# A change to a kernel

A Trainium2 kernel in Tile for eight cores. Each change is traced through the code before it is run; then its result is given, and at the end why.

## The inputs

From the reference program:

~~~python
kernel_name = 'mk_macaron_d1_jaxref_r4_eac462'
~~~

The reference program's inputs, by name, type and shape, before any split over the cores:

~~~text
L0_attn_x: bfloat16 [16, 512, 256]
L0_attn_c_attn_w: bfloat16 [768, 256]
L0_attn_c_attn_b: bfloat16 [768]
L0_attn_q2l_w: bfloat16 [32, 16]
L0_attn_q2l_b: bfloat16 [32]
L0_attn_kv2l_w: bfloat16 [32, 16]
L0_attn_kv2l_b: bfloat16 [32]
L0_attn_l2o_w: bfloat16 [16, 32]
L0_attn_l2o_b: bfloat16 [16]
L0_attn_wqk_w: bfloat16 [32, 32]
L0_attn_wqk_b: bfloat16 [32]
L0_attn_cproj_w: bfloat16 [256, 256]
L0_attn_cproj_b: bfloat16 [256]
L0_ffn_wg: bfloat16 [64, 256]
L0_ffn_shared_w1: bfloat16 [1536, 256]
L0_ffn_shared_w2: bfloat16 [256, 768]
L0_ffn_expert_w1: bfloat16 [64, 1536, 256]
L0_ffn_expert_w2: bfloat16 [64, 256, 768]
~~~

## The kernel

This version passes the check below. Parts that the changes do not touch are left out, as marked.

~~~python
from contextlib import ExitStack, contextmanager
from itertools import chain
import numpy as np
import concourse.bass as bass
from concourse import mybir
from concourse.kernels.custom_comms import mesh
G8 = [list(range(8))]
A = mybir.AluOpType
AF = mybir.ActivationFunctionType
AX = mybir.AxisListType
BF, FH, F32, I32 = mybir.dt.bfloat16, mybir.dt.float16, mybir.dt.float32, mybir.dt.int32
CAP = 160
SC = 32 ** -0.5
NROW = 10240
PIECES = []
for _h in range(2):
    _e, _k = 4 * _h, 5 * _h
    PIECES += [(_k, _e, 0, 128, 0), (_k + 1, _e, 128, 32, 0), (_k + 1, _e + 1, 0, 32, 32), (_k + 1, _e + 1, 32, 64, 64),
               (_k + 2, _e + 1, 96, 64, 0), (_k + 2, _e + 2, 0, 64, 64), (_k + 3, _e + 2, 64, 64, 0),
               (_k + 3, _e + 2, 128, 32, 64), (_k + 3, _e + 3, 0, 32, 96), (_k + 4, _e + 3, 32, 128, 0)]
CHUNKS = [(0, 3), (3, 5), (5, 7), (7, 8), (8, 10)]
def input_shard_spec():
    s = ("core_a", "core_b", "hbm")
    return {"L0_ffn_expert_w1": (s, None, None), "L0_ffn_expert_w2": (s, None, None)}
def _consts():
# ... lines 26 to 34 left out
    E = np.zeros((32, 512), np.float16)
# ... lines 36 to 53 left out
    def row(slot, r):
        for k0, k1 in CHUNKS:
            if slot < k1 * 128:
                return k0 * 1024 + r * (k1 - k0) * 128 + slot - k0 * 128
# ... lines 58 to 61 left out
        for k0, _ in CHUNKS:
# ... lines 63 to 65 left out
    c["rowc"] = np.tile(NROW - rb, (128, 1)).astype(np.float32)
    c["rthr"] = np.tile(thr, (128, 1)).astype(np.float32)
    c["rjmp"] = np.tile(jmp, (128, 1)).astype(np.float32)
    c["iota"] = np.tile(np.arange(512), (128, 1)).astype(np.float16)
    k = np.arange(10)
    c["rvec"] = ((k[None] * 128 + p[:, None]) % 160).astype(np.float32)
    T = np.arange(64)
# ... lines 73 to 76 left out
def kernel(tc, ins, outs):
# ... lines 78 to 82 left out
    V, S, P_ = nc.vector, nc.scalar, nc.gpsimd
    const = tc.sbuf_pool(name="const", bufs=1)
    with const as cp, ExitStack() as es:
        sp = es.enter_context(tc.sbuf_pool(name="sp0", bufs=1))
        cb = es.enter_context(tc.sbuf_pool(name="cb0", bufs=1, reuse_waits="tile"))
        wps = ExitStack()
        wp = wps.enter_context(tc.sbuf_pool(name="wprep", bufs=1, reuse_waits="tile"))
        PP, T = {}, {}
        def use(a, b=None, s=None, v=None):
            T.update(A=a, B=b or a, S=s or a, V=v or b or a)
        @contextmanager
        def banks(name, **bufs):
            with tc.psum_pool(name=name, bufs=1, reuse_waits="tile") as pool:
                PP.update(pool=pool, bufs=bufs)
                yield
        def bank(kind, dt=F32):
            t = T[kind]
            return PP["pool"].tile([128, 512 if dt == F32 else 1024], dt, name="ps", tag=t, bufs=PP["bufs"][t])
        def psA():
            return bank("A"), bank("A")
        def psB(dt=F32):
            return bank("B", dt)
        X = cp.tile([128, 8, 256], F32, name="X")
        xv = i["x"].rearrange("(u r) (l p) c -> p r u l c", r=8, p=128)
        wgT = cp.tile([128, 2, 64], BF, name="wgT")
        C = {}
        CONST = _consts()
        WP = ("E", "mqk", "m16", "m32", "E16")
        def load_consts(pool, names, dt, nm, q):
            npdt = np.float32 if dt == F32 else np.float16
            w = sum(CONST[n].shape[1] for n in names)
            pk = np.zeros((128, w), npdt)
            t = pool.tile([128, w], dt, name="c_" + nm)
            o = 0
            for n in names:
                h, k = CONST[n].shape
                pk[:h, o:o + k] = CONST[n]
                C[n] = t[0:h, o:o + k]
                o += k
            q.dma_start(out=t[:], in_=nc.inline_tensor(pk, name="k_" + nm)[:, :])
        idf = cp.tile([128, 128], F32, name="idf")
        P_.memset(idf[:], 0.0)
        P_.affine_select(idf[:], idf[:], [[-1, 128]], A.not_equal, 1.0, base=0, channel_multiplier=1)
        idb = cp.tile([128, 128], BF, name="idb")
        V.tensor_copy(idb[:], idf[:])
        idh = cp.tile([128, 128], FH, name="idh")
        V.tensor_copy(idh[:], idf[:])
        C["identf"], C["ident"] = idf[:], idh[:]
        Xb = [wp.tile([128, 8, 256], BF, name="Xb")]
        wgn = cp.tile([64, 256], BF, name="wgn")
# ... lines 133 to 137 left out
        sw1 = cp.tile([128, 2, 1536], BF, name="sw1")
        sw2 = cp.tile([128, 6, 256], BF, name="sw2")
        cpT = cp.tile([128, 2, 256], BF, name="cpT")
        w1T = cp.tile([128, 8, 2, 1536], BF, name="w1T")
        w2T = cp.tile([128, 8, 6, 256], BF, name="w2T")
        def load_weights():
            nc.sync.dma_start_transpose(sw1[:], i["shared_w1"][:, :])
            nc.sync.dma_start_transpose(sw2[:], i["shared_w2"][:, :])
            nc.sync.dma_start_transpose(cpT[:], i["cproj_w"][:, :])
            for e in range(8):
                nc.sync.dma_start_transpose(w1T[:, e], i["expert_w1"][e])
                nc.sync.dma_start_transpose(w2T[:, e], i["expert_w2"][e])
        nh = cp.tile([128, 16], F32, name="nh")
        V.memset(nh[:], -0.5)
        def layernorm(pool, xs, n, name):
            st = pool.tile([128, n, 6], F32, name="st" + name, bufs=2)
            mv = pool.tile([128, n, 2], F32, name="mv" + name, bufs=2)
            for l in range(n):
                V.bn_stats(st[:, l, :], xs(l))
                V.bn_aggr(mv[:, l, :], st[:, l, :])
            V.tensor_scalar(mv[:, :, 1], mv[:, :, 1], 1e-5, None, A.add)
            P_.tensor_tensor(mv[:, :, 1], mv[:, :, 1], nh[:, 0:n], A.pow)
            return mv
        grpf = cp.tile([128, 8], F32, name="grpf")
# ... lines 162 to 167 left out
        xnd = [nc.dram_tensor(f"xnd{u}", [512, 256], FH) for u in range(2)]
        xall = nc.dram_tensor("xall", [8192, 256], FH)
        yall = [nc.dram_tensor(f"yall{z}", [NROW + 128, 256], FH) for z in range(2)]
        ones = cp.tile([128, 128], FH, name="ones")
        P_.memset(ones[:], 1.0)
        on64 = cp.tile([64, 64], F32, name="on64")
        P_.memset(on64[:], 1.0)
        ngt = [cp.tile([1, 4], I32, name=f"ng{z}") for z in range(2)]
        ngf = [cp.tile([1, 1], F32, name=f"ngf{z}") for z in range(2)]
        neg1 = cp.tile([128, 128], BF, name="neg1")
        P_.memset(neg1[:], -1.0)
        cmask = cp.tile([128, 768], BF, name="cmask")
# ... lines 180 to 182 left out
        V1 = [cp.tile([128, 4, 16, 17], BF, name=f"V1{j}") for j in range(2)]
        for j in range(2):
            P_.memset(V1[j][:, :, :, 16:17], 1.0)
        kxf = cp.tile([1, 1], F32, name="kxf")
        LATE = 2
        def xr(z, u, l):
            return X[:, u * 4 + l, :]
        def route_half(z, u, rp, xnT, Gm, send, gates=True, early=None):
            mv = layernorm(rp, (lambda l: Xb[0][:, u * 4 + l, :]) if z == 0 else (lambda l: xr(z, u, l)), 4, "f")
            xn = rp.tile([128, 4, 256], F32, name="xn")
            for l in range(4):
                V.tensor_scalar(xn[:, l, :], Xb[0][:, u * 4 + l, :] if z == 0 else xr(z, u, l), mv[:, l, 0:1], mv[:, l, 1:2], A.subtract, A.mult)
            if z == 1 and gates:
                xnh = rp.tile([128, 4, 256], FH, name="xnh")
# ... lines 197 to 202 left out
            xlT = rp.tile([128, 2, 512], FH, name="xlT")
# ... lines 204 to 216 left out
            lg = rp.tile([128, 4, 64], F32, name="lg")
            m8 = rp.tile([128, 4, 8], F32, name="m8")
# ... lines 219 to 221 left out
            ex = rp.tile([128, 4, 64], F32, name="ex")
            mk = rp.tile([128, 4, 64], F32, name="mk")
# ... lines 224 to 226 left out
            zs = rp.tile([128, 4, 2], F32, name="zs")
# ... lines 228 to 238 left out
        cpb = cp.tile([1, 256], BF, name="cpb")
        Wq = cp.tile([128, 2, 2, 512], FH, name="Wq")
        Wk = cp.tile([128, 2, 2, 512], FH, name="Wk")
        Wv = cp.tile([128, 2, 256], FH, name="Wv")
        BDw = cp.tile([128, 128], FH, name="BDw")
        bq = cp.tile([128, 8], F32, name="bq")
        bk = cp.tile([128, 8], F32, name="bk")
        bw = cp.tile([128, 1], F32, name="bw")
        yb = cp.tile([128, 2], F32, name="yb")
        def fold_loads(wp):
# ... lines 249 to 251 left out
            w.cw = wp.tile([128, 6, 256], BF, name="cw")
            nc.sync.dma_start(out=w.cw[:], in_=i["c_attn_w"].rearrange("(j p) c -> p j c", p=128))
            w.cb = wp.tile([128, 6], BF, name="cb")
            nc.sync.dma_start(out=w.cb[:], in_=i["c_attn_b"].rearrange("(j p) -> p j", p=128))
            w.raw = {}
            for n, src, shape in (("q2", i["q2l_w"][:, :], (32, 16)), ("kv2", i["kv2l_w"][:, :], (32, 16)),
                                  ("wqk", i["wqk_w"][:, :], (32, 32)), ("l2o", i["l2o_w"].rearrange("o l -> l o"), (32, 16))):
                w.raw[n] = wp.tile(list(shape), BF, name="r0" + n)
                nc.sync.dma_start(out=w.raw[n][:], in_=src)
            w.bcol = {}
            for n, ln in (("q2l_b", 32), ("kv2l_b", 32), ("wqk_b", 32), ("l2o_b", 16)):
                w.bcol[n] = wp.tile([ln, 1], BF, name="b" + n)
# ... lines 264 to 266 left out
        def fold_weights(w):
            wp, cw, cb, bcol = w.pool, w.cw, w.cb, w.bcol
            def rep(n):
                h, k = w.raw[n].shape
                r = wp.tile([h, 128 // k, k], BF, name="r1" + n)
                V.tensor_copy(r[:], w.raw[n][:].unsqueeze(1).to_broadcast([h, 128 // k, k]))
                return r[:].rearrange("l a d -> l (a d)")
            q2, kv2, wqk, l2oT = rep("q2"), rep("kv2"), rep("wqk"), rep("l2o")
            def blockdiag(lhsT, rhs, mask, n, w):
                ps = psB()
                mm(ps[:, :w], lhsT, rhs, start=True, stop=True)
                t = wp.tile([128, w], FH, name="bd" + n)
                k = mask.shape[1]
                V.tensor_tensor(t[:].rearrange("p (a b) -> p a b", b=k), ps[:, :w].rearrange("p (a b) -> p a b", b=k),
                                mask.unsqueeze(1).to_broadcast([128, w // k, k]), A.mult)
                return t
# ... lines 283 to 315 left out
        def swiglu(out, t, x1, x2):
            S.activation(t, x2, AF.Silu)
            V.tensor_tensor(out, x1, t, A.mult)
        def shared(z, u, sp, xnT, dst):
            act = sp.tile([128, 6, 512], FH, name="sact")
            for f in range(6):
                ps = psA()
                for v in (1, 0):
                    for cc in range(2):
                        mm(ps[v][:], sw1[:, cc, (f + 6 * v) * 128:(f + 6 * v) * 128 + 128], xnT[:, cc, :], start=cc == 0, stop=cc == 1)
                sl = sp.tile([128, 512], FH, name="sl", bufs=2)
                swiglu(act[:, f, :], sl[:], ps[0][:], ps[1][:])
                yield
            for l in range(4):
                ps = psB()
                for f in range(6):
                    mm(ps[:, 0:256], act[:, f, l * 128:l * 128 + 128], sw2[:, f, :], start=f == 0, stop=f == 5)
                V.scalar_tensor_tensor(dst(l), ps[:, 0:256], 0.5, xr(z, u, l), A.mult, A.add)
                yield
        def invert(z, rp, Ga, r):
            U = len(Ga)
            nt, ngr = 32 * U, 4 * U
            Gv = [g.rearrange("p r (l e) -> p r l e", e=64) for g in Ga]
            Go = rp.tile([128, 8, nt], FH, name="Go")
            for u in range(U):
                V.tensor_copy(Go[:, :, u * 32:u * 32 + 32].rearrange("p e (r l) -> p r l e", l=4), Gv[u][:, :, :, bass.ds(pid * 8, 8)])
            Mo = rp.tile([128, 8, nt], FH, name="Mo")
            V.tensor_scalar(Mo[:].rearrange("p e t -> p (e t)"), Go[:].rearrange("p e t -> p (e t)"), 0.0, None, A.is_gt)
            Xr = rp.tile([nt, 8, 260], FH, name="Xr")
# ... lines 345 to 357 left out
            bs = rp.tile([nt, 2, 8], F32, name="bs")
# ... lines 359 to 361 left out
            oh = rp.tile([nt, 8, CAP], FH, name="oh", tag="oh")
            oh2 = rp.tile([nt, 8, CAP], FH, name="oh2", tag="oh2")
# ... lines 364 to 369 left out
            cols = rp.tile([128, 10, 3], F32, name="cols")
            pcn = rp.tile([128, 10], F32, name="pcn")
            for k in range(10):
# ... lines 373 to 377 left out
                rr = rp.tile([128, 1], F32, name="rr", bufs=2)
                V.tensor_tensor(rr[:], C["rvec"][:, k:k + 1], ps[:, 256:257], A.subtract)
                jk = rp.tile([128, 128], FH, name="jk", bufs=2)
                V.tensor_scalar(jk[:], ps[:, 0:128], rr[:], 0.0, A.is_le, A.add, accum_out=pcn[:, k:k + 1])
                jk2 = rp.tile([128, 128], FH, name="jk2", bufs=2)
                V.scalar_tensor_tensor(jk2[:], C["iota"][:, 0:128], pcn[:, k:k + 1], ps[:, 128:256], A.is_equal, A.mult, accum_out=r.wsl[:, k:k + 1])
                tk = rp.tile([128, 1], F32, name="tk", bufs=2)
# ... lines 385 to 388 left out
            for u in range(U):
                for h in range(4):
                    Ma = rp.tile([128, 8, 64], FH, name="Ma", bufs=2)
                    V.tensor_scalar(Ma[:].rearrange("p (r l) e -> p r (l e)", r=2), Ga[u][:, h * 2:h * 2 + 2, :], 0.0, None, A.is_gt)
                    for t in range(8):
                        T = u * 32 + h * 8 + t
                        mm(ps[0:64, T:T + 1], Ma[:, t, :], ones[:, 0:1], start=True, stop=True)
            yield
            cnt = rp.tile([64, nt], F32, name="cnt")
            V.tensor_copy(cnt[:], ps[0:64, 0:nt])
            cum = rp.tile([64, nt], F32, name="cum")
            V.tensor_tensor_scan(cum[:], on64[:, 0:nt], cnt[:], 0.0, A.mult, A.add)
            full = rp.tile([64, ngr], FH, name="full")
# ... lines 402 to 405 left out
            need = rp.tile([1, 8], F32, name="need")
# ... lines 407 to 411 left out
            r.Mg = Mg = r.pool.tile([128, ngr, 64], FH, name="Mg")
            for u in range(U):
                V.tensor_scalar(Mg[:, u * 4:u * 4 + 4, :].unsqueeze(2), Ga[u].rearrange("p (j s) f -> p j s f", s=2)[:, :, bass.ds(pid // 4, 1), bass.ds(pid % 4 * 64, 64)], 0.0, None, A.is_gt)
            r.bse = bse = r.pool.tile([64, ngr], F32, name="bse")
# ... lines 416 to 418 left out
        def rows(z, rp, r):
            Mg, bse = r.Mg, r.bse
            n = Mg.shape[1]
            if n == 4:
                t = rp.tile([128, 4, 256], F32, name="rt")
                pg, v1, hi, kk_ = [t[:, j, :].rearrange("p (g e) -> p g e", g=n) for j in range(4)]
            else:
                t = [cb.tile([128, 2, 512], F32, name="rt", tag="yc", bufs=2) for _ in range(2)]
                pg, v1, hi, kk_ = [t[j // 2][:, j % 2, :].rearrange("p (g e) -> p g e", g=n) for j in range(4)]
            k8 = rp.tile([128, n, 8], F32, name="k8")
            Db = rp.tile([64, n, 64], FH, name="Db", tag="esl", bufs=2)
            V.tensor_tensor(Db[:], C["ident"][0:64, 0:64].unsqueeze(1).to_broadcast([64, n, 64]), bse[:].unsqueeze(2).to_broadcast([64, n, 64]), A.mult)
            ps = psB()
            mm(ps[:, 0:n * 64], C["triX"], Mg[:].rearrange("p g e -> p (g e)"), start=True, stop=False)
            mm(ps[:, 0:n * 64], ones[0:64, :], Db[:].rearrange("p g e -> p (g e)"), start=False, stop=True)
            S.copy(pg, ps[:, 0:n * 64].rearrange("p (g e) -> p g e", g=n))
            yield
            V.scalar_tensor_tensor(v1, pg, float(CAP), Mg[:], A.is_lt, A.mult)
            yield
            V.tensor_tensor(hi, pg, C["rthr"].unsqueeze(1).to_broadcast([128, n, 64]), A.is_ge)
            yield
            V.tensor_tensor(hi, hi, C["rjmp"].unsqueeze(1).to_broadcast([128, n, 64]), A.mult)
            yield
            V.tensor_tensor(kk_, C["rowc"].unsqueeze(1).to_broadcast([128, n, 64]), pg, A.subtract)
            yield
            V.tensor_tensor(kk_, kk_, hi, A.subtract)
            yield
            V.tensor_tensor(kk_, kk_, v1, A.mult)
            yield
            for g in range(n):
                V.max(k8[:, g, :], kk_[:, g, :])
            V.tensor_scalar(r.rows[:, 0:n].rearrange("p g k -> p (g k)"), k8[:].rearrange("p g k -> p (g k)"), -1.0, float(NROW), A.mult, A.add)
            if z == 1:
                kf = rp.tile([128, 2], FH, name="kf")
                V.tensor_scalar(kf[:], k8[:, 2:4, LATE], 0.0, None, A.is_gt)
                ps = psB()
                mm(ps[0:1, 0:2], ones[:, 0:1], kf[:], start=True, stop=True)
                V.tensor_reduce(kxf[:], ps[0:1, 0:2], AX.X, A.add)
                V.tensor_scalar(ngt[1][:, 1:2], kxf[:], 0.5, None, A.is_gt)
        def experts(z, fp, r, tags=("c", "d"), fill="d", flags=lambda: None, other=None):
            xgT = fp.tile([128, 2, 1280], FH, name="xgT")
            xgs = {}
            def norm(k0, n):
                mv = layernorm(fp, lambda l: xgs[k0 + l][:], n, f"g{n}")
                for l in range(n):
                    xh = fp.tile([128, 256], FH, name="xgh", bufs=5)
                    V.tensor_scalar(xh[:], xgs[k0 + l][:], mv[:, l, 0:1], mv[:, l, 1:2], A.subtract, A.mult)
                    xgs[k0 + l] = xh
            def tr(k):
                ps = psB(FH)
                for cc in range(2):
                    nc.tensor.transpose(ps[:, cc * 128:cc * 128 + 128], xgs[k][:, cc * 128:cc * 128 + 128], C["ident"])
                V.tensor_copy(xgT[:, :, k * 128:k * 128 + 128], ps[:, 0:256].rearrange("p (a b) -> p a b", a=2))
            src = i["x"].rearrange("b t c -> (b t) c") if z == 0 else xall[:, :]
            for k in range(10):
                xgs[k] = fp.tile([128, 256], BF if z == 0 else FH, name="xg", bufs=10)
                P_.indirect_dma_start(xgs[k][:], None, src, bass.IndirectOffsetOnAxis(ap=r.idx[:, k:k + 1], axis=0))
                if z == 1:
                    tr(k)
# ... lines 478 to 484 left out
            zr = fp.tile([1, 256], FH, name="zr", tag="cm", bufs=2)
# ... lines 486 to 489 left out
            ysl = fp.tile([128, 10, 256], FH, name="ysl")
            yT = fp.tile([128, 2, 1280], FH, name="yT")
            ya = yall[z][0:NROW, :]
            nx = len(other.outs) if other else 0
            with tc.collective(replica_groups=G8, shared_outs=[ya] + (other.outs if other else []), sems=len(CHUNKS) + nx) as cc:
                if other:
                    other.start(cc, cc.sems[len(CHUNKS):])
                rw = rows(z, fp, r)
                eact = {}
                incs = []
                done = 0
                def second(e):
                    nonlocal done
                    ps = psB()
                    for h in range(2):
                        for f in range(6):
                            mm(ps[:, h * CAP:h * CAP + CAP], w2T[:, e, f, h * 128:h * 128 + 128], eact[e][:, f, :], start=f == 0, stop=f == 5)
                    V.tensor_copy(yT[:, :, e * CAP:e * CAP + CAP], ps[:, 0:2 * CAP].rearrange("p (h c) -> p h c", h=2))
                    while done < 10 and (done + 1) * 128 <= (e + 1) * CAP:
                        ps = psB(FH)
                        for h in range(2):
                            nc.tensor.transpose(ps[:, h * 128:h * 128 + 128], yT[:, h, done * 128:done * 128 + 128], C["ident"])
                        S.activation(ysl[:, done, :], ps[:, 0:256], AF.Copy, scale=r.wsl[:, done:done + 1])
                        done += 1
                        for j, (k0, k1) in enumerate(CHUNKS):
                            if done == k1:
                                dst = yall[z][k0 * 1024:k1 * 1024, :].rearrange("(r k p) c -> p r k c", k=k1 - k0, p=128)
                                incs.append((cc.sems[j], cc.remote_dma_broadcast_einops(
                                    dst, ysl[:, k0:k1, :], remote_sem=cc.sems[j], repeat="R p k c -> S p R k c"), dst))
                for e in range(8):
                    act = fp.tile([128, 6, CAP], FH, name="eact", bufs=3)
                    eact[e] = act
                    for f3 in range(2):
# ... lines 523 to 528 left out
                        sl = fp.tile([128, 3 * CAP], FH, name="esl", tag="esl", bufs=2)
# ... lines 530 to 533 left out
                    if e == 3 and other:
                        other.middle(cc)
                    if e == 6:
                        run(rw)
                        flags()
                    if e:
                        second(e - 1)
                second(7)
                if other:
                    other.end(cc)
                for sem, inc, dst in incs:
                    cc.wait_inc(sem, inc, acquire=[dst])
        def gather(z, r, yg, g, ks, k0=0):
            for k in ks:
                P_.indirect_dma_start(yg[:, k - k0, :], None, yall[z][:, :], bass.IndirectOffsetOnAxis(ap=r.rows[:, g, k:k + 1], axis=0))
        def total(parts):
            ps = psB()
            for k, t in enumerate(parts):
                last = mm(ps[:, 0:256], C["ident"], t, start=k == 0, stop=k == len(parts) - 1)
            return ps, last.ins
        def combine(z, r, g, emit):
            yg = cb.tile([128, 8, 256], FH, name="yg", tag="yc", bufs=2)
            gather(z, r, yg, g, range(8))
            ps, _ = total([yg[:, k, :] for k in range(8)])
            cm = cb.tile([128, 256], BF if z else FH, name="cm", bufs=2)
            if z == 0:
                V.tensor_scalar(cm[:], ps[:, 0:256], 0.5, None, A.mult)
            else:
                bt = cb.tile([128, 256], BF, name="bt")
                nc.sync.dma_start(out=bt[:], in_=out[bass.ds(pid * 128 + g * 1024, 128), :])
                V.scalar_tensor_tensor(cm[:], ps[:, 0:256], 0.5, bt[:], A.mult, A.add)
            ca = cb.tile([128, 8, 256], BF if z else FH, name="ca", tag="yc", bufs=2)
            gates_all(ca[:], cm[:])
            emit(g, ca)
        def add_own(g, ca):
            u = g // 4
            xl = X[:, 4 * u:4 * u + 4, :].rearrange("p l c -> p (l c)")
            src = ca[:].rearrange("p (s l) c -> p s (l c)", s=2)[:, bass.ds(pid % 2, 1), :].rearrange("p s f -> p (s f)")
            V.scalar_tensor_tensor(xl, src, grpf[:, g:g + 1], xl, A.mult, A.add)
        def attn_in(E, xin):
            mv = layernorm(E.ap, xin, 4, "a")
            xh = E.ap.tile([128, 4, 256], FH, name="xh")
# ... lines 576 to 589 left out
        def attn(E, x, bad, segs=((0, 1, 2, 3),)):
# ... lines 591 to 593 left out
            H = {}
            def stage_a(hg):
                jt, ii = hg // 2, hg % 2
                qf = E.ap.tile([128, 512], FH, name="qf", bufs=2)
                kr = E.KR[hg % len(E.KR)]
                kf = E.ap.tile([128, 512], FH, name="kf")
                for W, b, isq in ((Wq, bq, True), (Wk, bk, False)):
                    ta = E.ap.tile([128, 2, 512], FH, name="ta", bufs=E.tb)
# ... lines 602 to 617 left out
                if not safe:
                    jk = E.ap.tile([128, 512], FH, name="qk", tag="xh")
                    acc = E.ap.tile([128, 1], F32, name="acc", bufs=2)
                    ab = E.ap.tile([128, 1], BF, name="ab", bufs=2)
                    nb = E.ap.tile([128, 1], F32, name="nb", bufs=3)
# ... lines 623 to 630 left out
                ngm = E.ap.tile([128, 4, 4, 32], FH, name="ngm")
                P_.memset(ngm[:].rearrange("p a b c -> p (a b c)"), 0.0)
                mx = E.ap.tile([128, 4, 4], F32, name="mx")
                for qt in range(4):
# ... lines 635 to 640 left out
                    for hh in range(4):
                        jk = E.ap.tile([128, 512], FH, name="jkm", tag="xh")
                        V.tensor_tensor_reduce(jk[:, 0:w], pss[hh][:, 0:w], cmask[:, 640 - w:640], 1.0, -3e38, A.add, A.max, accum_out=mx[:, qt, hh:hh + 1])
                V.tensor_scalar(ngm[:, :, :, 0:4], mx[:].unsqueeze(2).to_broadcast([128, 4, 4, 4]), -1.0, None, A.mult)
                ngT = E.ap.tile([128, 512], FH, name="ngT")
# ... lines 646 to 674 left out
            def av(hg):
# ... lines 676 to 682 left out
                if not safe:
                    ok = E.ap.tile([128, 2, 16], F32, name="ok", bufs=2)
# ... lines 685 to 687 left out
                rec = E.ap.tile([128, 4, 4], F32, name="rec", bufs=2)
# ... lines 689 to 691 left out
            PT = {}
# ... lines 693 to 709 left out
            yT = E.ap.tile([128, 2, 512], FH, name="yT", tag="xh")
# ... lines 711 to 722 left out
            if not safe:
                gh = E.ap.tile([128, 4], FH, name="gh")
# ... lines 725 to 729 left out
        def routing(z, fp):
            r = K()
            r.pool = fp
            r.idx = fp.tile([128, 10], I32, name=f"idx{z}")
            r.wsl = fp.tile([128, 10], F32, name=f"wsl{z}")
            r.rows = fp.tile([128, 8, 8], I32, name=f"rows{z}")
            return r
        def nested(ng, g, f, most=8, more=None):
            with tc.If(ng > g):
                if g == most:
                    more()
                else:
                    f(g)
                    if g < 7:
                        nested(ng, g + 1, f, most, more)
        def run(*gens):
            last = None
            for g in gens:
                for last in g:
                    pass
            return last
# ... lines 751 to 753 left out
        bad = cp.tile([1, 2], F32, name="bad")
        def env(j, pool, ap):
            E = K()
            E.ap, E.V1, E.nh, E.tb, E.KR = ap, V1[j], 4, 2, []
            E.pt = lambda p: E.ap.tile([128, 2, 1280], BF, name="PT", bufs=3)
            E.xT = pool.tile([128, 2, 512], FH, name=f"xT{j}")
            E.ysb = pool.tile([128, 4, 16, 16], FH, name=f"ysb{j}")
            E.good = pool.tile([128, 4], F32, name=f"good{j}")
            return E
        def keys(pool, n):
            kr = [pool.tile([128, 4, 512], FH, name=f"kr{j}") for j in range(n)]
            for k in kr:
                V.memset(k[:].rearrange("p h t -> p (h t)"), 0.0)
            return kr
        def gates_all(out, src):
            mesh.tile_mesh_allgather_device(tc, out, src, "R p f -> S p R f", replica_groups=G8)
        bt8 = cb.tile([128, 8, 256], BF, name="bt8")
        bx = {}
        def base(u):
            if u == 0:
                xs = cb.tile([128, 8, 256], BF, name="xs", tag="yc", bufs=2)
                P_.memset(xs[:].rearrange("p a c -> p (a c)"), 0.0)
                dst = lambda l: xs[:, bass.ds(pid % 2 * 4 + l, 1), :].rearrange("p a c -> p (a c)")
                bx[0] = xs
            else:
                xo = cb.tile([128, 4, 256], BF, name="xo", tag="yc", bufs=2)
                dst = lambda l: xo[:, l, :]
                bx[1] = xo
            yield from shared(1, u, sp, xnT[u], dst)
        def exchange0():
            mesh.tile_mesh_alltoall_device(tc, bt8[:], bx[0][:], replica_groups=G8)
        def exchange1():
            xo = bx[1]
            ov = out[4096:8192, :].rearrange("(r l p) c -> p r l c", r=8, l=4)
            for h in range(2):
                cx = cb.tile([128, 8, 2, 256], BF, name="cx", tag="ca2")
                mesh.tile_mesh_allgather_device(tc, cx[:].rearrange("p r l c -> p r (l c)"), xo[:, 2 * h:2 * h + 2, :].rearrange("p l c -> p (l c)"),
                                                "R p f -> S p R f", replica_groups=G8)
                for l in range(2):
                    nc.sync.dma_start(out=ov[:, :, 2 * h + l, :], in_=cx[:, :, l, :])
        def slow(z, r):
            with tc.sbuf_pool(name="sg", bufs=1) as r.pool:
                with tc.sbuf_pool(name="sG", bufs=1) as rg:
                    Gm = rg.tile([128, 2, 256], FH, name="Gm")
                    G2 = rg.tile([128, 8, 512], FH, name="G2")
                    with tc.sbuf_pool(name="sr", bufs=1) as rp:
                        if z == 0:
                            Xb[0] = rp.tile([128, 8, 256], BF, name="Xb")
                            for u in range(2):
                                nc.sync.dma_start(out=Xb[0][:, 4 * u:4 * u + 4, :], in_=xv[:, bass.ds(pid, 1), u, :, :].rearrange("p r l c -> p (r l) c"))
                        for u in range(2):
                            route_half(z, u, rp, xnT[u], Gm[:, u, :], lambda: None)
                    gates_all(G2[:], Gm[:].rearrange("p u f -> p (u f)"))
                    with tc.sbuf_pool(name="si", bufs=1) as rp:
                        run(invert(z, rp, [G2[:, :, u * 256:u * 256 + 256] for u in range(2)], r))
                with tc.sbuf_pool(name="se", bufs=1) as fp:
                    run(experts(z, fp, r))
        xnT = [sp.tile([128, 2, 512], FH, name=f"xnT{u}") for u in range(2)]
        xbk = nc.dram_tensor("xbk", [128, 2048], F32)
        def backup(u):
            nc.sync.dma_start(out=xbk[:, u * 1024:u * 1024 + 1024], in_=X[:, 4 * u:4 * u + 4, :].rearrange("p l c -> p (l c)"))
        r = r0 = routing(0, sp)
        Ea = env(0, sp, cb)
        with banks("p0", c=4, d=2, f=2):
            use("c")
            with tc.sbuf_pool(name="rg0", bufs=1) as rg:
                Gm = rg.tile([128, 256], FH, name="Gm")
                G2 = rg.tile([128, 8, 256], FH, name="G2")
                with tc.sbuf_pool(name="ra0", bufs=1, reuse_waits="tile") as rp:
                    ps = psB(BF)
                    for cc in range(2):
# ... lines 825 to 833 left out
                for u in range(2):
                    P_.tensor_copy(X[:, 4 * u:4 * u + 4, :], Xb[0][:, 4 * u:4 * u + 4, :])
                with tc.sbuf_pool(name="rb0", bufs=1, reuse_waits="tile") as rp:
                    use("c")
                    run(invert(0, rp, [G2[:]], r))
# ... lines 839 to 841 left out
                    with low(), tc.issue_after(r.last.ins):
                        run(shared(0, 1, sp, xnT[1], xb))
                        attn_in(Ea, xb)
            with tc.sbuf_pool(name="ex0", bufs=1, reuse_waits="tile") as fp:
                use("c", "d")
                run(experts(0, fp, r, fill="f"))
# ... lines 848 to 851 left out
        with banks("p1", s=4, m=2, f=2):
            with tc.sbuf_pool(name="ap", bufs=1, reuse_waits="tile") as ap:
                Ea.ap, Ea.KR = ap, keys(ap, 2)
                ata = attn(Ea, xb, bad[:, 0:1], ((0, 1), (2,), (3,)))
                def some_attn(k):
                    use("m", s="s")
                    for _ in range(k):
                        if next(ata, None) == "pause":
                            break
                    use("f")
                cm = cb.tile([128, 2, 256], FH, name="cm2")
                ca = cb.tile([128, 8, 2, 256], FH, name="ca2", tag="ca2")
                yg = [cb.tile([128, 8, 256], FH, name="yg", tag="yc", bufs=2) for g in range(2)]
# ... lines 865 to 867 left out
                with tc.collective(replica_groups=G8, shared_outs=[ca[:]], sems=1) as cc:
# ... lines 869 to 877 left out
                    inc = cc.remote_dma_broadcast_einops(ca[:], cm[:], remote_sem=cc.sems[0], repeat="R p g f -> S p R g f")
                    cc.wait_inc(cc.sems[0], inc, acquire=[ca[:]])
                own = cp.tile([128, 1], F32, name="own")
                V.tensor_tensor(own[:], grpf[:, 0:1], grpf[:, 1:2], A.add)
# ... lines 882 to 897 left out
            Gm = rg.tile([128, 256], FH, name="Gm")
            G2 = rg.tile([128, 8, 256], FH, name="G2")
            use("m")
            with tc.sbuf_pool(name="ra1", bufs=1, reuse_waits="tile") as rp:
                xa = xall[0:4096, :].rearrange("(r l p) c -> p r l c", l=4, p=128)
                blk = ExitStack()
                K2 = K()
                def early(xnh):
                    K2.cc = cc = blk.enter_context(tc.collective(replica_groups=G8, shared_outs=[xa, G2[:]], sems=2))
                    K2.inc = cc.remote_dma_broadcast_einops(xa, xnh[:], remote_sem=cc.sems[0], repeat="R p l c -> S p R l c")
                def send():
                    cc = K2.cc
                    inc = cc.remote_dma_broadcast_einops(G2[:], Gm[:], remote_sem=cc.sems[1], repeat="R p f -> S p R f")
                    cc.wait_inc(cc.sems[1], inc, acquire=[G2[:]])
                    cc.wait_inc(cc.sems[0], K2.inc, acquire=[xa])
                    blk.close()
                last = route_half(1, 0, rp, xnT[0], Gm[:], send, early=early)
            use("f")
            Ea.ap, Ea.KR, Ea.nh, Ea.tb = ap2, keys(ap2, 1), 2, 1
            Ea.pt = lambda p: (cb, sp)[p % 2].tile([128, 2, 1280], BF, name="PT", tag=("yc", "sact")[p % 2], bufs=2 - p % 2)
            with low():
                run(ata)
        with banks("p3", c=4, d=2, f=2):
            with rgs:
                with tc.sbuf_pool(name="ra2", bufs=1, reuse_waits="tile") as rp:
                    use("f")
                    with low(), tc.issue_after(last):
                        route_half(1, 1, rp, xnT[1], None, None, gates=False)
                        run(base(1))
                with tc.sbuf_pool(name="rb1", bufs=1, reuse_waits="tile") as rp:
# ... lines 928 to 932 left out
                    with low():
                        fl = sp.tile([128, 2], FH, name="fl")
                        P_.memset(fl[:], 0.0)
                        V.tensor_copy(fl[0:1, :], bad[:])
                        fla = sp.tile([128, 8, 2], FH, name="fla")
                        gates_all(fla[:], fl[:])
                        sl = sp.tile([1, 4], F32, name="slo")
# ... lines 940 to 945 left out
            with tc.sbuf_pool(name="ex1", bufs=1, reuse_waits="tile") as fp:
                use("c", "d")
                def flags():
                    V.tensor_tensor(sl[:, 2:3], sl[:, 1:2], kxf[:], A.max)
                    V.tensor_copy(ngt[1][:, 2:4], sl[:, 1:3])
                    r.anyf = nc.values_load(ngt[1][0:1, 3:4], min_val=0, max_val=128)
                o = K()
                cx = fp.tile([128, 8, 4, 256], BF, name="cx1")
                o.outs = [cx[:], bt8[:]]
                def start(cc, sems):
                    o.incs = [(sems[0], cc.remote_dma_broadcast_einops(cx[:].rearrange("p r l c -> p r (l c)"), bx[1][:].rearrange("p l c -> p (l c)"),
                                                                       remote_sem=sems[0], repeat="R p f -> S p R f"), cx[:]),
                              (sems[1], cc.remote_dma_broadcast_einops(bt8[:], bx[0][:], remote_sem=sems[1], rearrange="R P S F -> S P R F"), bt8[:])]
                def middle(cc):
                    sem, inc, dst = o.incs[0]
                    cc.wait_inc(sem, inc, acquire=[dst])
                    ov = out[4096:8192, :].rearrange("(r l p) c -> p r l c", r=8, l=4)
                    for l in range(4):
                        nc.sync.dma_start(out=ov[:, :, l, :], in_=cx[:, :, l, :])
                def end(cc):
                    sem, inc, dst = o.incs[1]
                    cc.wait_inc(sem, inc, acquire=[dst])
                o.start, o.middle, o.end = start, middle, end
                run(experts(1, fp, r, fill="f", flags=flags, other=o))
        with tc.sbuf_pool(name="cb1", bufs=1, reuse_waits="tile") as fp, banks("p4", c=4, m=2, d=2):
            def store(g, ca):
                for s in range(2):
                    (nc.sync, nc.scalar)[s].dma_start(out=out[g * 1024 + s * 512:g * 1024 + s * 512 + 512, :].rearrange("(l p) c -> p l c", p=128),
                                                      in_=ca[:, s * 4:s * 4 + 4, :])
            use("d")
            one = lambda g: combine(1, r, g, store)
            extra = fp.tile([128, 2, 256], FH, name="extra")
            V.memset(extra[:].rearrange("p g c -> p (g c)"), 0.0)
            with tc.If(r.anyf > 0):
                redo = nc.values_load(ngt[1][0:1, 2:3], min_val=0, max_val=1)
                with tc.If(redo > 0):
                    V.tensor_copy(ngt[1][:, 3:4], sl[:, 0:1])
                    again = nc.values_load(ngt[1][0:1, 3:4], min_val=0, max_val=1)
                    with tc.If(again > 0):
# ... lines 985 to 989 left out
                        def more():
                            slow(0, r0)
                            use("c", "d")
                            ng2 = nc.values_load(ngt[0][0:1, 0:1], min_val=1, max_val=8)
                            nested(ng2, 4, own)
                        nested(ng, 2, own, 4, more)
                        with tc.sbuf_pool(name="ap3", bufs=1) as ap:
                            E = env(0, ap, ap)
                            E.KR = keys(ap, 1)
                            E.pt = lambda p: ap.tile([128, 2, 1280], BF, name="PT", bufs=2)
                            use("m", s="c")
                            for x in (xb, x0):
                                attn_in(E, x)
                                run(attn(E, x, None))
                        with tc.sbuf_pool(name="sr", bufs=1) as rp:
                            for u in range(2):
                                route_half(1, u, rp, xnT[u], None, None, gates=False)
                        run(base(1))
                        exchange1()
                        run(base(0))
                        exchange0()
                    use("c", "d")
# ... lines 1012 to 1015 left out
                with tc.If(kx > 0):
                    for g in (2, 3):
                        ye = cb.tile([128, 8, 256], FH, name="ye", tag="yc", bufs=2)
                        gather(1, r, ye, g, range(LATE, 8), LATE)
                        ps, _ = total([ye[:, k, :] for k in range(8 - LATE)])
                        S.copy(extra[:, g - 2, :], ps[:, 0:256])
                nested(ng, 4, one)
            bt = bt8[:].rearrange("p (g s) c -> p g s c", s=2)[:, :, bass.ds(pid // 4, 1), :].rearrange("p g s c -> p (g s) c")
            cab = cb.tile([128, 2, 8, 256], BF, name="cab", tag="ca2")
            ca = [fp.tile([128, 8, 256], BF, name=f"ca{g}") for g in range(2)] + [cab[:, j] for j in range(2)]
            shape = lambda g: ca[g][:] if g < 2 else ca[g]
            cm = fp.tile([128, 4, 256], BF, name="cm4")
            with tc.collective(replica_groups=G8, shared_outs=[shape(g) for g in range(4)], sems=4) as cc:
                incs = {}
                def fetch(g):
                    if g < 2:
                        yg = cb.tile([128, 8, 256], FH, name="yg", tag="yc", bufs=2)
                        gather(1, r, yg, g, range(8))
                        parts = [yg[:, k, :] for k in range(8)]
                    else:
                        yl = fp.tile([128, LATE, 256], FH, name="yl", bufs=2)
                        gather(1, r, yl, g, range(LATE))
                        parts = [yl[:, k, :] for k in range(LATE)] + [extra[:, g - 2, :]]
                    ps, _ = total(parts)
                    V.scalar_tensor_tensor(cm[:, g, :], ps[:, 0:256], 0.5, bt[:, g, :], A.mult, A.add)
                def send(g):
                    incs[g] = cc.remote_dma_broadcast_einops(shape(g), cm[:, g, :], remote_sem=cc.sems[g], repeat="R p f -> S p R f")
                def arrive(g):
                    cc.wait_inc(cc.sems[g], incs[g], acquire=[shape(g)])
                    store(g, shape(g))
                fetch(2)
                fetch(3)
                fetch(0)
                send(2)
                send(3)
                fetch(1)
                send(0)
# ... lines 1053 to 1058 left out
~~~

## The check

Each version is built for the chip and then run in the instruction-level simulator with its race detector on. The run must end, and the outputs must be finite and agree with the reference within bounds. A version can fail by a data race, a semaphore race, a deadlock, NaN or inf, wrong values, a read of memory that it has not written, or a refusal by the build. The simulator fills memory that was never written with NaN and refuses most reads of bytes that still belong to an earlier tile. Tile gives a tile its slot at its first write; tiles of one tag take their slots in the order in which the code first writes them, while other ready work may be reordered; a deadlock over slots is found when the kernel is built.

## Change 1, to the kernel above

~~~diff
--- before.py
+++ after.py
@@ -455,7 +455,7 @@
                 mm(ps[0:1, 0:2], ones[:, 0:1], kf[:], start=True, stop=True)
                 V.tensor_reduce(kxf[:], ps[0:1, 0:2], AX.X, A.add)
                 V.tensor_scalar(ngt[1][:, 1:2], kxf[:], 0.5, None, A.is_gt)
-        def experts(z, fp, r, tags=("c", "d"), fill="d", flags=lambda: None, other=None):
+        def experts(z, fp, r, tags=("c", "d"), fill="d", flags=lambda: None, other=None, nxg=10):
             xgT = fp.tile([128, 2, 1280], FH, name="xgT")
             xgs = {}
             def norm(k0, n):
@@ -471,7 +471,7 @@
                 V.tensor_copy(xgT[:, :, k * 128:k * 128 + 128], ps[:, 0:256].rearrange("p (a b) -> p a b", a=2))
             src = i["x"].rearrange("b t c -> (b t) c") if z == 0 else xall[:, :]
             for k in range(10):
-                xgs[k] = fp.tile([128, 256], BF if z == 0 else FH, name="xg", bufs=10)
+                xgs[k] = fp.tile([128, 256], BF if z == 0 else FH, name="xg", bufs=nxg)
                 P_.indirect_dma_start(xgs[k][:], None, src, bass.IndirectOffsetOnAxis(ap=r.idx[:, k:k + 1], axis=0))
                 if z == 1:
                     tr(k)
@@ -492,8 +492,6 @@
             ya = yall[z][0:NROW, :]
             nx = len(other.outs) if other else 0
             with tc.collective(replica_groups=G8, shared_outs=[ya] + (other.outs if other else []), sems=len(CHUNKS) + nx) as cc:
-                if other:
-                    other.start(cc, cc.sems[len(CHUNKS):])
                 rw = rows(z, fp, r)
                 eact = {}
                 incs = []
@@ -531,8 +529,6 @@
                         if e:
                             next(rw, None)
                     yield
-                    if e == 3 and other:
-                        other.middle(cc)
                     if e == 6:
                         run(rw)
                         flags()
@@ -540,9 +536,11 @@
                         second(e - 1)
                 second(7)
                 if other:
-                    other.end(cc)
+                    other.start(cc, cc.sems[-1])
                 for sem, inc, dst in incs:
                     cc.wait_inc(sem, inc, acquire=[dst])
+                if other:
+                    other.end(cc)
         def gather(z, r, yg, g, ks, k0=0):
             for k in ks:
                 P_.indirect_dma_start(yg[:, k - k0, :], None, yall[z][:, :], bass.IndirectOffsetOnAxis(ap=r.rows[:, g, k:k + 1], axis=0))
@@ -780,8 +778,6 @@
                 dst = lambda l: xo[:, l, :]
                 bx[1] = xo
             yield from shared(1, u, sp, xnT[u], dst)
-        def exchange0():
-            mesh.tile_mesh_alltoall_device(tc, bt8[:], bx[0][:], replica_groups=G8)
         def exchange1():
             xo = bx[1]
             ov = out[4096:8192, :].rearrange("(r l p) c -> p r l c", r=8, l=4)
@@ -807,7 +803,7 @@
                     with tc.sbuf_pool(name="si", bufs=1) as rp:
                         run(invert(z, rp, [G2[:, :, u * 256:u * 256 + 256] for u in range(2)], r))
                 with tc.sbuf_pool(name="se", bufs=1) as fp:
-                    run(experts(z, fp, r))
+                    run(experts(z, fp, r, nxg=8))
         xnT = [sp.tile([128, 2, 512], FH, name=f"xnT{u}") for u in range(2)]
         xbk = nc.dram_tensor("xbk", [128, 2048], F32)
         def backup(u):
@@ -951,21 +947,16 @@
                     r.anyf = nc.values_load(ngt[1][0:1, 3:4], min_val=0, max_val=128)
                 o = K()
                 cx = fp.tile([128, 8, 4, 256], BF, name="cx1")
-                o.outs = [cx[:], bt8[:]]
-                def start(cc, sems):
-                    o.incs = [(sems[0], cc.remote_dma_broadcast_einops(cx[:].rearrange("p r l c -> p r (l c)"), bx[1][:].rearrange("p l c -> p (l c)"),
-                                                                       remote_sem=sems[0], repeat="R p f -> S p R f"), cx[:]),
-                              (sems[1], cc.remote_dma_broadcast_einops(bt8[:], bx[0][:], remote_sem=sems[1], rearrange="R P S F -> S P R F"), bt8[:])]
-                def middle(cc):
-                    sem, inc, dst = o.incs[0]
-                    cc.wait_inc(sem, inc, acquire=[dst])
+                o.outs = [cx[:]]
+                def start(cc, sem):
+                    o.inc = (sem, cc.remote_dma_broadcast_einops(cx[:].rearrange("p r l c -> p r (l c)"), bx[1][:].rearrange("p l c -> p (l c)"),
+                                                                 remote_sem=sem, repeat="R p f -> S p R f"))
+                def end(cc):
+                    cc.wait_inc(*o.inc, acquire=[cx[:]])
                     ov = out[4096:8192, :].rearrange("(r l p) c -> p r l c", r=8, l=4)
                     for l in range(4):
                         nc.sync.dma_start(out=ov[:, :, l, :], in_=cx[:, :, l, :])
-                def end(cc):
-                    sem, inc, dst = o.incs[1]
-                    cc.wait_inc(sem, inc, acquire=[dst])
-                o.start, o.middle, o.end = start, middle, end
+                o.start, o.end = start, end
                 run(experts(1, fp, r, fill="f", flags=flags, other=o))
         with tc.sbuf_pool(name="cb1", bufs=1, reuse_waits="tile") as fp, banks("p4", c=4, m=2, d=2):
             def store(g, ca):
@@ -1007,7 +998,6 @@
                         run(base(1))
                         exchange1()
                         run(base(0))
-                        exchange0()
                     use("c", "d")
                     slow(1, r)
                     use("d")
@@ -1025,18 +1015,19 @@
             ca = [fp.tile([128, 8, 256], BF, name=f"ca{g}") for g in range(2)] + [cab[:, j] for j in range(2)]
             shape = lambda g: ca[g][:] if g < 2 else ca[g]
             cm = fp.tile([128, 4, 256], BF, name="cm4")
-            with tc.collective(replica_groups=G8, shared_outs=[shape(g) for g in range(4)], sems=4) as cc:
-                incs = {}
+            with tc.collective(replica_groups=G8, shared_outs=[shape(g) for g in range(4)] + [bt8[:]], sems=5) as cc:
+                incs, parts = {}, {}
                 def fetch(g):
                     if g < 2:
-                        yg = cb.tile([128, 8, 256], FH, name="yg", tag="yc", bufs=2)
+                        yg = cb.tile([128, 8, 256], FH, name="yg", tag="yc", bufs=2) if g else fp.tile([128, 8, 256], FH, name="yg0")
                         gather(1, r, yg, g, range(8))
-                        parts = [yg[:, k, :] for k in range(8)]
+                        parts[g] = [yg[:, k, :] for k in range(8)]
                     else:
                         yl = fp.tile([128, LATE, 256], FH, name="yl", bufs=2)
                         gather(1, r, yl, g, range(LATE))
-                        parts = [yl[:, k, :] for k in range(LATE)] + [extra[:, g - 2, :]]
-                    ps, _ = total(parts)
+                        parts[g] = [yl[:, k, :] for k in range(LATE)] + [extra[:, g - 2, :]]
+                def add(g):
+                    ps, _ = total(parts[g])
                     V.scalar_tensor_tensor(cm[:, g, :], ps[:, 0:256], 0.5, bt[:, g, :], A.mult, A.add)
                 def send(g):
                     incs[g] = cc.remote_dma_broadcast_einops(shape(g), cm[:, g, :], remote_sem=cc.sems[g], repeat="R p f -> S p R f")
@@ -1045,10 +1036,16 @@
                     store(g, shape(g))
                 fetch(2)
                 fetch(3)
+                inc = cc.remote_dma_broadcast_einops(bt8[:], bx[0][:], remote_sem=cc.sems[4], rearrange="R P S F -> S P R F")
                 fetch(0)
+                cc.wait_inc(cc.sems[4], inc, acquire=[bt8[:]])
+                add(2)
+                add(3)
+                add(0)
                 send(2)
                 send(3)
                 fetch(1)
+                add(1)
                 send(0)
                 arrive(2)
                 arrive(3)
~~~

### Trace

1. The diff, hunk by hunk.
 - `experts` gains `nxg=10`, and the tag `xg` takes `bufs=nxg`.
 - `other.start(cc, cc.sems[len(CHUNKS):])` goes from the top of the collective, and `other.middle(cc)` goes from e == 3.
 - After `second(7)` comes `other.start(cc, cc.sems[-1])`; `other.end(cc)` follows the chunk waits.
 - `exchange0` is removed, along with its call after `run(base(0))`.
 - `slow` calls `experts` with `nxg=8`.
 - `o.outs` is `[cx[:]]`; `start` sends only `cx`, and `end` waits and stores `cx` to `out`.
 - The last collective gains `bt8[:]` as an output and a fifth semaphore. `fetch` is split into `fetch` and `add`, `yg` of g = 0 moves to `fp` under the name `yg0`, and `bt8` is sent from `bx[0][:]` on `cc.sems[4]`.

2. Semaphores in `experts(1, ...)`. `CHUNKS` has 5 entries and `nx = len(other.outs)` is now 1, so `sems` is 6. `cc.sems[-1]` is index 5, while the chunks use 0 to 4. Index 5 gets one send and one wait in `end`. With `other` None, nx = 0 and neither call runs. No index is shared, so this closes.

3. The `cx` data. `bx[1]` is written by `base(1)` before `experts`, and it is now read after `second(7)`. Could the held slot block `experts(1)` itself? The tag `yc` has `bufs=2`, so `xs` and `xo` can fill it during the main pass. Inside `experts`, only `rows` may ask for `yc`, and only if `n` is not 4. In the main pass `route_half(1, 1, ...)` runs with `gates=False`, and G2 is [128, 8, 256], which is one half. That fits U = 1 and ngr = 4, although the call to `invert` is among the left-out lines. With n = 4 the `rt` tile comes from `rp`, so `yc` is not asked for there.

4. Stores of `cx`. In `end`, `cc.wait_inc(*o.inc, acquire=[cx[:]])` precedes the four `nc.sync.dma_start` calls. Tile orders the reads after the acquire. Rows 4096 to 8191 of `out` are next touched under the `If` by `exchange1` and by `combine`, both tracked through `out`. This closes.

5. `nxg=8` in `slow`. For z == 1, `tr(k)` follows each load and is one reader of the tile. Later readers in `norm` sit partly in left-out lines. For z == 0, the load of k = 8 needs the tile of k = 0 to be released, whose readers are in `norm(k0, n)`. The scheduler may issue that ready work while the load waits for its slot, and a group of at most 8 leaves enough slots. The exact groups are left out, so no fault is claimed.

6. Space. `yg0` adds 8 * 256 * 2 = 4096 bytes per partition in `cb1`, and `nxg=8` takes back 2 * 512 = 1024 bytes in the nested `se` pool. The whole total cannot be formed from the printed lines.

7. Last collective. `sems=5`: indices 0 to 3 go to `send(g)` and 4 to `bt8`, each with one send and one wait. `add(2)` reads `bt`, a view of `bt8`, after `cc.wait_inc(cc.sems[4], inc, acquire=[bt8[:]])`. `parts[g]` is filled by `fetch(g)` before `add(g)` for g = 2, 3, 0, 1. The two `yl` tiles have `bufs=2` and are both live until their `add`, which fits. `cm[:, g, :]` is written by `add(g)` before `send(g)` for 2, 3 and 0. These close.

8. The moved read of `bx[0]`. Which tile does it name? The code traced last before it is inside `with tc.If(again > 0)`: `run(base(1))`, `exchange1()`, `run(base(0))`. `base(0)` executes `xs = cb.tile(..., tag="yc", bufs=2)` and `bx[0] = xs`. That Python assignment happens whenever the body is traced. So the later `bt8` send reads this second `xs`, call it xs2. Formerly `exchange0()` read xs2 right after `base(0)`, and nothing needed it after that. Now its last accessor is the send in the final collective, after all the `If` blocks, so xs2 owns one of the two `yc` slots until then.

9. Who asks for `yc` between the two points? First comes `slow(1, r)`. It calls `invert(z, rp, [G2[:, :, u * 256:...] for u in range(2)], r)`, so U = 2 and `ngr = 4 * U` = 8, and `Mg` is [128, 8, 64]. In `rows`, `n = Mg.shape[1]` = 8, so the `else` branch runs: `t = [cb.tile([128, 2, 512], F32, name="rt", tag="yc", bufs=2) for _ in range(2)]`. Each is 2 * 512 * 4 = 4096 bytes, the size of a slot.

10. Are both `rt` tiles live at once? `pg` and `v1` are in t[0]; `hi` and `kk_` are in t[1].
 - `S.copy(pg, ...)` first writes t[0], which takes one slot.
 - `V.tensor_tensor(hi, pg, ...)` first writes t[1], which needs a second slot while reading t[0].
 - `V.tensor_tensor(kk_, kk_, v1, A.mult)` still reads t[0] later.

 So two slots are required together, and xs2 holds one of the two.

11. Can t[1] get its slot otherwise? t[0] cannot be released before `kk_ * v1`, which needs t[1]. xs2 cannot be released before the `bt8` send, which lies after the enclosing `If`, and instructions inside an `If` are not interleaved with those outside. The write of `hi` waits for the send and the send waits for the block holding `hi`. That is a cycle over slots, and it holds whatever the runtime flags are, since the block is always built.

12. Other `yc` users after it: `ye`, and `combine` with `yg` then `ca`. `fetch(1)` needs one slot. A second fault lies behind: with `again` equal to 0 at run time, xs2 is never written, yet the send reads it, so the first `xs` is not what is sent. That could show only in a run.

13. Weighing. The slot cycle in steps 9 to 11 is met at build on every schedule. The unwritten xs2 is met later, only if the build ends. A space refusal cannot be excluded but is not shown. The forecast is a deadlock over the two `yc` slots, found when the kernel is built.

Verdict before the run: it deadlocks (chance of passing: 5 in 100).

### Result

The version deadlocked.

~~~text
concourse.bass_interp.DeadlockException: Deadlock detected!
Tile rt_8288 (needed by I-8350, InstTensorTensor from kernel.py::438) is waiting for a slot of tag 'yc' of pool 'cb0' (bufs=2); all of that tag's slots are held by rt_8287, xs_7585.
Tile eact_8570 (needed by I-8587, InstTensorTensor from kernel.py::318) is waiting for a slot of tag 'eact' (without tag= or offset=, a tile's tag is its name) of pool 'se' (bufs=3); all of that tag's slots are held by eact_8387, eact_8443, eact_8517.
Tile esl_8639 (needed by I-8640, InstActivation from kernel.py::317) is waiting for a slot of tag 'esl' (without tag= or offset=, a tile's tag is its name) of pool 'se' (bufs=2); all of that tag's slots are held by esl_8585, esl_8602.
Tile ps_8643 (needed by I-8644, InstMatmult from kernel.py::526) is waiting for a slot of tag 'c' of pool 'p4' (bufs=4); all of that tag's slots are held by ps_8571, ps_8588, ps_8625, ps_8626.
If the tiles on a line above must be live at the same time, raise bufs= for their tag or give some of them another tag.
Core 0, ins I-8368, InstTensorTensor from kernel.py::440 deadlocked waiting for instruction I-8350, InstTensorTensor from kernel.py::438 to complete in instruction I-8368
Core 0, ins I-8423, InstTensorTensor from kernel.py::444 deadlocked waiting for instruction I-8405, InstTensorTensor from kernel.py::442 to complete in instruction I-8423
Core 0, ins I-8423, InstTensorTensor from kernel.py::444 deadlocked waiting for instruction I-8368, InstTensorTensor from kernel.py::440 to complete in instruction I-8423
Core 0, ins I-8461, InstTensorTensor from kernel.py::446 deadlocked waiting for instruction I-8423, InstTensorTensor from kernel.py::444 to complete in instruction I-8461
Core 0, ins I-8479, InstMax from kernel.py::449 deadlocked waiting for instruction I-8461, InstTensorTensor from kernel.py::446 to complete in instruction I-8479
[cut]
~~~

## Trying a fix

Steps 8 to 11 found this fault: rt_8287 and xs_7585 hold both `yc` slots, so rt_8288 and I-8350 wait. The repair tried here releases `xs` before `slow(1, r)` and also cures step 12's unwritten tile when `again` is 0. A DRAM copy does both without another slot.

~~~diff
--- before.py
+++ after.py
@@ -807,4 +807,7 @@
         xnT = [sp.tile([128, 2, 512], FH, name=f"xnT{u}") for u in range(2)]
         xbk = nc.dram_tensor("xbk", [128, 2048], F32)
+        xsd = nc.dram_tensor("xsd", [128, 2048], BF)
+        def keep():
+            nc.sync.dma_start(out=xsd[:, :], in_=bx[0][:].rearrange("p a c -> p (a c)"))
         def backup(u):
             nc.sync.dma_start(out=xbk[:, u * 1024:u * 1024 + 1024], in_=X[:, 4 * u:4 * u + 4, :].rearrange("p l c -> p (l c)"))
@@ -958,4 +961,5 @@
                         nc.sync.dma_start(out=ov[:, :, l, :], in_=cx[:, :, l, :])
                 o.start, o.end = start, end
+                keep()
                 run(experts(1, fp, r, fill="f", flags=flags, other=o))
         with tc.sbuf_pool(name="cb1", bufs=1, reuse_waits="tile") as fp, banks("p4", c=4, m=2, d=2):
@@ -999,4 +1003,5 @@
                         exchange1()
                         run(base(0))
+                        keep()
                     use("c", "d")
                     slow(1, r)
@@ -1037,5 +1042,7 @@
                 fetch(2)
                 fetch(3)
-                inc = cc.remote_dma_broadcast_einops(bt8[:], bx[0][:], remote_sem=cc.sems[4], rearrange="R P S F -> S P R F")
+                xs = cb.tile([128, 8, 256], BF, name="xs", tag="yc", bufs=2)
+                nc.sync.dma_start(out=xs[:].rearrange("p a c -> p (a c)"), in_=xsd[:, :])
+                inc = cc.remote_dma_broadcast_einops(bt8[:], xs[:], remote_sem=cc.sems[4], rearrange="R P S F -> S P R F")
                 fetch(0)
                 cc.wait_inc(cc.sems[4], inc, acquire=[bt8[:]])
~~~

Each `xs` now ends its life at `keep()`, so `rows` can take both `yc` slots. The final send reads a tile loaded unconditionally from `xsd`, which holds the main pass's values or those of the repeat. At that point only the reload and the `yg` of g = 1 need `yc`. SBUF does not grow. The remaining risks are the order of the DRAM accesses across the `If` and a left-out use of `exchange0` or `bt8`. Chance of passing: 80 in 100.

The patched version passed the check.

The run confirms that the patched version builds and ends with right values; it was not run on a chip. The patch cures the slot cycle and keeps the moved exchange. It gives up sending straight from `bx[0][:]`: the block now goes to `xsd` and back, through a `yc` tile. The result does not show which value `again` had, so the copy made in the redo body is not separately proven.

## Why change 1 failed

A tile keeps its slot until its last accessor, and instructions inside an `If` are not interleaved with those after it. A tile made in the body of `tc.If(again > 0)` but read after the outermost `If` therefore leaves one slot fewer for everything that the enclosing blocks still have to run, `slow(1, r)` included. Before the change `exchange0()` was the last reader of that `xs` and came before `slow(1, r)`, so both slots were free for the `rt` pair.

The second rule concerns the name: `bx[0]` is bound while the code is traced, whatever the flags are at run time. A read after the `If` must name a tile that is written on each path.

On a chip. The build stops while the instructions are being ordered, so no program exists and nothing reaches a chip.

The trace in hindsight. The forecast was right; steps 8 to 11 decided it. Step 3 says that `xs` and `xo` "can fill it during the main pass"; it missed that in the failing version nothing reads the first `xs`, since `bx[0]` is rebound before the moved send is traced, so that tile gives its slot back after its last write. That n = 4 there rests on the left-out call to `invert`, as the step says. Step 9 is wrong to call 4096 bytes the size of a slot: tiles of one tag share slots sized to the largest, and the `PT` tile that `cb` holds under the tag `yc` takes 2 * 1280 * 2 = 5120 bytes. The cycle turns on the number of slots, so this changes nothing in the forecast. Step 12 is sound that `bx[0]` names a tile written only in the redo body. The patched version copies to `xsd` on either path and reloads from there, so it lacks that second fault, which no run showed alone. Step 5 rested on left-out grouping in `norm`, and step 6 could not total the space; the patched version keeps `nxg=8` and `yg0` and passes, so neither stops the build.

To carry over. When a change moves the last read of a tile past an `If`, count every tile of its tag that the block between needs, against `bufs`, and check which Python object the name holds when the moved read is traced.
